# A change to a kernel

A Trainium2 kernel in raw Bass. Each change is traced through the code before it is run; then its result is given, and at the end why.

## The inputs

From the reference program:

~~~python
kernel_name = 'mk_lm_tower_d2_tok_ids1024_r4_66d633'
~~~

The reference program's inputs, by name, type and shape:

~~~text
x: int32 [16, 512]
L0_tok_emb_table: float32 [64, 179]
L0_tok_proj_w: float32 [77, 2112]
L0_tok_proj_b: float32 [77]
L0_tok_window: float32 [64]
L0_attn_Wq: float32 [256, 256]
L0_attn_Wk: float32 [256, 256]
L0_attn_Wv: float32 [256, 256]
L0_attn_Wproj: float32 [256, 256]
L0_attn_lambda_q1: float32 [8]
L0_attn_lambda_k1: float32 [8]
L0_attn_lambda_q2: float32 [8]
L0_attn_lambda_k2: float32 [8]
L0_ffn_gate_w: float32 [256, 32]
L0_ffn_shared_gate_w: float32 [256, 512]
L0_ffn_shared_up_w: float32 [256, 512]
L0_ffn_shared_down_w: float32 [512, 256]
L0_ffn_routed_gate_w: float32 [32, 256, 512]
L0_ffn_routed_up_w: float32 [32, 256, 512]
L0_ffn_routed_down_w: float32 [32, 512, 256]
L1_attn_qkv_w: float32 [768, 256]
L1_attn_qkv_b: float32 [768]
L1_attn_r_w1: float32 [64, 256]
L1_attn_r_b1: float32 [64]
L1_attn_r_w2: float32 [16, 64]
L1_attn_r_b2: float32 [16]
L1_ffn_w_router: float32 [256, 16]
L1_ffn_w_fc: float32 [16, 256, 128]
L1_ffn_w_gate: float32 [16, 256, 128]
L1_ffn_w_proj: float32 [16, 128, 256]
~~~

## The kernel

This version passes the check below. Parts that the changes do not touch are left out, as marked.

~~~python
import itertools
from contextlib import ExitStack
import numpy as np
import concourse.bass as bass
from concourse import mybir
ALU = mybir.AluOpType
ACT = mybir.ActivationFunctionType
AX = mybir.AxisListType
F32 = mybir.dt.float32
BF16 = mybir.dt.bfloat16
I32 = mybir.dt.int32
U32 = mybir.dt.uint32
P = 128
B, T, D = 16, 512, 256
V, D_EMB = 64, 179
D_STFT = D - D_EMB
FRAMES, FREQS, NFFT = 9, 33, 64
TILES = B * T // P
TPB = T // P
# ... lines 20 to 22 left out
class Bufs:
# ... lines 24 to 30 left out
    def sb(self, name, shape, dt=F32):
        return self.ctx.enter_context(self.nc.sbuf_tensor(f"{self.stage}_{name}", shape, dt))
    def ps(self, name, shape, dt=F32):
        return self.ctx.enter_context(self.nc.psum_tensor(f"{self.stage}_{name}", shape, dt))
    def sem(self, name):
        self.sems.append(self.nc.alloc_semaphore(f"{self.stage}_{name}"))
        return self.sems[-1]
def embed_tokens(nc, A, S, H):
    NBT = B * FRAMES
# ... lines 40 to 43 left out
    with ExitStack() as ctx:
# ... lines 45 to 52 left out
        frames = m.sb("frames", [NFFT, NBT, V])
# ... lines 54 to 185 left out
NH, HD = 16, 16
NG = 4
# ... lines 188 to 205 left out
def run_pairs(eng, slot, unrolled=False):
    def pair(j, first, last):
        for half in range(2):
            for g in range(NG):
                left = (1 - half) * NG + NG - 1 - g
# ... lines 211 to 226 left out
def diff_attention(nc, A, S, H):
    NPAIR, VD, GH = 8, 2 * HD, 4
# ... lines 229 to 238 left out
    with ExitStack() as ctx:
        m = Bufs(nc, ctx, "dif")
        wqk, wv, wo = m.sb("wqk", [P, 2, 2 * D]), m.sb("wv", [P, 2, D]), m.sb("wo", [P, 2, D])
        ident, rot = m.sb("ident", [P, P]), m.sb("rot", [P, 2, TPB, HD])
# ... lines 243 to 254 left out
        score, work = m.ps("score", [P, GH, T]), [m.ps(f"work{i}", [P, T]) for i in range(2)]
# ... lines 256 to 292 left out
        def _(dve):
# ... lines 294 to 310 left out
            def finish(at, g):
# ... lines 312 to 321 left out
            def event(key, at, n):
# ... lines 323 to 331 left out
                if key[0] == "O":
                    dve.wait_ge(work_full, full_at(n))
                    hh = H[:, bass.ds(at.b * TPB + 2 * x, 2), :]
# ... lines 335 to 359 left out
            def slot(at, g, left, first):
# ... lines 361 to 382 left out
        def _(pool):
# ... lines 384 to 389 left out
            def mask(at, g, s):
                pool.wait_ge(exp_done, unit(at, g, s) + 2)
                pool.sem_inc(passed, 1)
# ... lines 393 to 401 left out
            def slot(at, g, left, first):
# ... lines 403 to 416 left out
        def _(act):
            def exps(at, g, s):
# ... lines 419 to 421 left out
                nc.scalar.activation(prob[:, s, :, 0:WIDTH[s]], score[:, :, 0:WIDTH[s]], ACT.Exp, scale=HD ** 0.5).then_inc(exp_done, 1)
            def event(key, at, n):
                k, x = n[1] % 2, int(key[-1])
                if key[0] == "X":
                    act.wait_ge(work_full, full_at(n))
                    nc.scalar.activation(xT[:, x, :], work[k][:, :], ACT.Copy).then_inc(work_copied[k], 1)
                if key[0] == "Q":
# ... lines 429 to 431 left out
                    nc.scalar.activation(qk[:, x, :], work[k][:, :], ACT.Copy).then_inc(qk_copied, 1)
                    nc.scalar.activation(sq[:, x, :], work[k][:, :], ACT.Square).then_inc(work_copied[k], 1)
                if key[0] == "F":
                    act.wait_ge(work_full, full_at(n))
                    nc.scalar.activation(turned[:, at.half, x, :], work[k][:, :], ACT.Copy).then_inc(work_copied[k], 1)
            for k in range(2):
                nc.scalar.sem_inc(work_copied[k], 1)
            nc.scalar.sem_inc(exp_done, 1)
# ... lines 440 to 444 left out
            def slot(at, g, left, first):
# ... lines 446 to 451 left out
        def _(pe):
            def event(key, at, n):
# ... lines 454 to 463 left out
                flat = work[k]
# ... lines 465 to 501 left out
            pe.sem_inc(av_done, 3)
# ... lines 503 to 507 left out
            def slot(at, g, left, first):
                for s in range(STEPS_OF_GROUP):
# ... lines 510 to 518 left out
                    if (g, s) == (3, 1) and first_batch(at):
                        for k in range(2):
                            pe.wait_ge(work_copied[k], copied_at((0, START + EVENTS - 4 + k)))
                        pe.sem_inc(work_full, 2)
                        for k in range(2):
                            pe.sem_inc(work_copied[k], 1)
# ... lines 525 to 529 left out
def expert_stream(nc, m, N, I, STEP, *, turn_ready, x_of, place, down_of, mul_ready, mul_also, identT,
                  dve_more, act_first, act_more, pool_prog, sync_prog, finish, prologue_dve, dve_before, peel_first=False, dve_last=lambda dve: None):
# ... lines 532 to 535 left out
    s = {x: m.sem(x) for x in names}
# ... lines 537 to 547 left out
    def _(pe):
        for x, n in (("x_turned", 4), ("gu_full", 1), ("h_turned", 2), ("down_full", 1)):
            pe.sem_inc(s[x], n)
# ... lines 551 to 565 left out
        def turn_h(n, k):
            pe.wait_ge(s["hs_ready"], n + 3)
            pe.wait_ge(s["down_read"], n + 1)
            for c in range(NI):
                mm = nc.tensor.transpose(pD[k][:, c * P:(c + 1) * P], hs[:, k, c * P:(c + 1) * P], identT[:, :])
            mm.then_inc(s["h_turned"], 1)
        def down(n, k, q, i):
            w = down_of(pe, place(pe, n, q, i))
            pe.wait_ge(s["hT_ready"], n + 1)
            for c in range(NI):
                mm = nc.tensor.matmul(pD[k][:, 0:D], hT[:, k, c, :], w(c), start=c == 0, stop=c == NI - 1)
            mm.then_inc(s["down_full"], 1)
        turn(0, 0, 0, 0)
        turn(1, 1, 1, 0)
        multiply(0, 0, place(pe, 0, 0, 0))
        def step(n, k, q, i, left):
            where = place(pe, n + 1, (q + 1) % STEP, i + (q + 1) // STEP) if left >= 1 else None
            if left >= 2:
# ... lines 584 to 590 left out
    def _(act):
        act.sem_inc(s["xT_ready"], 2)
        def copy_x(n, k):
            act.wait_ge(s["x_turned"], n + 5)
            nc.scalar.activation(xT[:, k, :, :], pT[k][:, 0:D].rearrange("p (c t) -> p c t", c=2), ACT.Copy).then_inc(s["xT_ready"], 1)
# ... lines 596 to 599 left out
        def copy_h(n, k):
            act.wait_ge(s["h_turned"], n + 3)
            nc.scalar.activation(hT[:, k, :, :], pD[k][:, 0:NI * P].rearrange("p (c t) -> p c t", c=NI), ACT.Copy).then_inc(s["hT_ready"], 1)
# ... lines 603 to 615 left out
    def _(dve):
        dve.sem_inc(s["hs_ready"], 2)
        dve.sem_inc(s["down_read"], 2)
# ... lines 619 to 641 left out
class Norm:
    def __init__(self, m, of=""):
# ... lines 644 to 647 left out
        self.bn_done, self.aggr_done = m.sem(of + "bn_done"), m.sem(of + "aggr_done")
        self.var_done, self.rstd_ready, self.set = m.sem(of + "var_done"), m.sem(of + "rstd_ready"), m.sem(of + "norm_set")
# ... lines 650 to 652 left out
    def stats(self, nc, dve, H, g, first=0):
        for t in range(TPB):
            nc.vector.bn_stats(self.bn[:, t, :], H[:, bass.ds((first + g) * TPB + t, 1), :].squeeze(1)).then_inc(self.bn_done, 1)
# ... lines 656 to 659 left out
    def power(self, nc, pool, g):
        pool.wait_ge(self.aggr_done, g * TPB + TPB)
        nc.gpsimd.tensor_tensor(self.var[:, :], self.mv[:, :, 1:2].squeeze(2), self.eps[:, :], ALU.add).then_inc(self.var_done, 1)
        pool.wait_ge(self.var_done, g + 1)
        nc.gpsimd.tensor_tensor(self.rstd[:, :], self.var[:, :], self.half_neg[:, :], ALU.pow).then_inc(self.rstd_ready, 1)
    def apply(self, nc, dve, H, g, dst, ready, first=0):
        dve.wait_ge(self.rstd_ready, g + 1)
        for t in range(TPB):
            nc.vector.tensor_scalar(dst(t), H[:, bass.ds((first + g) * TPB + t, 1), :].squeeze(1), self.mv[:, t, 0:1],
                                    self.rstd[:, t:t + 1], ALU.subtract, ALU.mult).then_inc(ready, 1)
E1, I1 = 32, 512
SORT_TILES = 96
RING = 4
def top1_experts(nc, A, S, H, slot):
    with ExitStack() as ctx:
        m = Bufs(nc, ctx, "t1")
        tile_tab = m.sb("tile_tab", [P, 2, SORT_TILES], I32)
        end_tab = m.sb("end_tab", [P, RING + E1], I32)
        ident = m.sb("ident", [P, P])
        rows = m.sb("rows", [P, TILES, D])
# ... lines 680 to 686 stand in the diff
        routed_experts(nc, A, S, tile_tab, end_tab, ident, wgu, wd, xt, o, gu_in, wd_in, x_in)
def shared_expert(nc, A, S, H, rows, ident, slot, tile_tab, end_tab, next_gu, next_down, next_x, gu_in, wd_in, x_in):
    NI = I1 // P
    UNITS = B * NI
    GT = TILES // 4
    SORT = 7 * NI + 2
    SCALE = SORT + 13
    XR = 8
    def routes(i):
        return [b for b in (2 * i + 1, 2 * i + 2) if b < B]
    x_order = [("R", 0), ("F", 0)]
# ... lines 698 to 700 left out
    for i in range(B):
        r = routes(i)
        for n in range(2):
            if n < len(r):
                for c in range(2):
                    x_number["R", r[n], c] = len(x_number)
            if i + 1 < B:
                x_number["F", i + 1, n] = len(x_number)
# ... lines 709 to 720 stand in the diff
        hot = m.sb("hot", [P, TILES, E1], BF16)
        tot, run, flag = (m.sb(x, [P, E1, TILES]) for x in ("tot", "run", "flag"))
        ntile, end, base = m.sb("ntile", [P, E1]), m.sb("end", [P, E1]), m.sb("base", [P, E1])
        tile_f = m.sb("tile_f", [P, SORT_TILES])
        norm = Norm(m)
# ... lines 726 to 728 left out
        names = ("first_in", "loaded", "sort_loaded", "zero_set", "zeroed", "xn_ready", "x_turned", "x_copied", "lg_full", "lg_read", "max_ready",
                 "index_ready", "top_ready", "gate_full", "silu_done", "up_full", "hT_ready", "down_full", "added",
                 "flag_set", "step", "counted", "count_read", "score_ready", "slot_ready", "scaled")
        (first_in, loaded, sort_loaded, zero_set, zeroed, xn_ready, x_turned, x_copied, lg_full, lg_read, max_ready,
         index_ready, top_ready, gate_full, silu_done, up_full, hT_ready, down_full, added,
         flag_set, step, counted, count_read, score_ready, slot_ready, scaled) = (m.sem(x) for x in names)
        scattered = [m.sem(f"scattered{k}") for k in range(XR)]
        block = ctx.enter_context(nc.Block())
        LOADED = 16 * 3
        SUMS_AT = {SORT + 1 + g: g for g in range(4)}
        PRE_AT = {SORT + 8 + g: g for g in range(4)}
        @block.sync
        def _(sp):
            for dst, src in ((ident[:, :], "ident"), (wr[:, :, :], "gate_w")):
# ... lines 743 to 766 stand in the diff
            pool.wait_ge(flag_set, 1)
            nc.gpsimd.memset(flag[:, :, 0:1], 0.0).then_inc(flag_set, 1)
            pool.wait_ge(norm.set, 2)
            for b in range(B):
                norm.power(nc, pool, b)
# ... lines 772 to 785 stand in the diff
                n = x_number[kind, b, c]
                if kind == "R":
                    pe.wait_ge(xn_ready, b * TPB + TPB)
                if n:
                    pe.wait_ge(x_copied, n)
                for t in range(TPB):
                    mm = nc.tensor.transpose(pT[:, t * P:(t + 1) * P], rows[:, b * TPB + t, c * P:(c + 1) * P], ident[:, :])
                mm.then_inc(x_turned, 1)
            def logits(b):
                pe.wait_ge(x_copied, x_number["R", b, 1] + 1)
# ... lines 796 to 817 left out
            def down(u):
                i, c = u // NI, u % NI
                pe.wait_ge(hT_ready, u + 1)
                for t in range(TPB):
                    if c == 0 and i:
                        pe.wait_ge(added, (i - 1) * TPB + t + 1)
                    mm = nc.tensor.matmul(pD[t][:, 0:D], hT[:, u % 3, t * P:(t + 1) * P], wd[:, c, :], start=c == 0, stop=c == NI - 1)
                mm.then_inc(down_full, 1)
# ... lines 826 to 866 left out
        def _(act):
            def copy_x(kind, b, c):
                act.wait_ge(x_turned, x_number[kind, b, c] + 1)
                if kind == "R" and b:
                    act.wait_ge(lg_full, b)
                dst = xr_T[:, c, :] if kind == "R" else xf_T[:, b % 2, c, :]
                nc.scalar.activation(dst, pT[:, :], ACT.Copy).then_inc(x_copied, 1)
            def silu(u):
                act.wait_ge(gate_full, u + 1)
                if u >= 2:
                    act.wait_ge(hT_ready, u - 1)
                nc.scalar.activation(sil[:, u % 2, :], pG[:, :], ACT.Silu).then_inc(silu_done, 1)
# ... lines 879 to 885 stand in the diff
            for u in range(UNITS):
                i, c = u // NI, u % NI
                r = routes(i)
                b = r[c // 2] if c // 2 < len(r) else None
                silu(u)
                if c % 2 == 0 and b is not None:
                    copy_x("R", b, 0)
                    copy_x("R", b, 1)
                if c % 2 and i + 1 < B:
# ... lines 895 to 900 stand in the diff
                    for t in range(4 * (u - SCALE), 4 * (u - SCALE) + 4):
                        scale(t)
        @block.vector
        def _(dve):
# ... lines 905 to 909 left out
            def gated(u):
                dve.wait_ge(silu_done, u + 1)
                dve.wait_ge(up_full, u + 1)
                if u >= 3:
                    dve.wait_ge(down_full, u - 2)
                nc.vector.tensor_tensor(hT[:, u % 3, :], sil[:, u % 2, :], pU[:, :], ALU.mult).then_inc(hT_ready, 1)
            def add(i):
                dve.wait_ge(down_full, i * NI + NI)
                for t in range(TPB):
                    hh = H[:, i * TPB + t, :]
                    nc.vector.tensor_tensor(hh, pD[t][:, 0:D], hh, ALU.add).then_inc(added, 1)
            def apply(b):
                norm.apply(nc, dve, H, b, lambda t: rows[:, b * TPB + t, :], xn_ready)
            def largest(b):
                dve.wait_ge(lg_full, b + 1)
                nc.vector.tensor_copy(lg[:, :, :], pL[:, 0:TPB * E1].rearrange("p (t e) -> p t e", t=TPB)).then_inc(lg_read, 1)
# ... lines 926 to 932 left out
                    nc.vector.max_index(mi[:, t, :], mx[:, t, :], lg[:, t, :]).then_inc(index_ready, 1)
                dve.wait_ge(index_ready, b * TPB + TPB)
                nc.vector.tensor_copy(top[:, b * TPB:(b + 1) * TPB], mx[:, :, 0:1].squeeze(2)).then_inc(top_ready, 1)
                nc.vector.tensor_copy(top_i[:, b * TPB:(b + 1) * TPB], mi[:, :, 0:1].squeeze(2)).then_inc(top_ready, 1)
# ... lines 937 to 943 stand in the diff
                link(nc.vector.tensor_tensor(hot[:, :, :], iota[:, 0:E1].unsqueeze(1).to_broadcast([P, TILES, E1]),
                                             top_i[:, :].unsqueeze(2).to_broadcast([P, TILES, E1]), ALU.is_equal))
                assert n[0] == HOT_STEP
            def read_sums(g):
                dve.wait_ge(counted, g + 1)
                nc.vector.tensor_copy(tot[:, :, g * GT:(g + 1) * GT], pL[:, :].rearrange("p (t e) -> p e t", e=E1)).then_inc(count_read, 1)
# ... lines 950 to 972 left out
            def slots():
                link(nc.vector.tensor_reduce(slot_f[:, :], place, AX.X, ALU.add))
                nc.vector.tensor_copy(slot[:, :], slot_f[:, :]).then_inc(slot_ready, 1)
# ... lines 976 to 1011 left out
            nc.vector.memset(zeros[:, :], 0.0).then_inc(zero_set, 1)
# ... lines 1013 to 1026 left out
                    else:
                        norm.stats(nc, dve, H, coming)
                sort(u)
            add(B - 1)
HOT_STEP = 3
def routed_experts(nc, A, S, tile_tab, end_tab, ident, wgu, wd, xt, o, gu_in, wd_in, x_in):
    with ExitStack() as ctx:
        m = Bufs(nc, ctx, "ro")
# ... lines 1035 to 1041 stand in the diff
            e = pe.value_load(tile_tab[0:1, 0, bass.ds(n, 1)], min_val=0, max_val=E1 - 1)
            r = pe.value_load(tile_tab[0:1, 1, bass.ds(n, 1)], min_val=0, max_val=RING - 1)
            return e, r
        def mul_ready(pe, where):
            e, r = where
            pe.wait_ge(gu_in, e * 16 + 16)
            w = lambda a: (lambda c: wgu[:, bass.ds(r, 1), c, a:a + I1].squeeze(1))
            return w(0), w(I1)
        def down_of(pe, where):
# ... lines 1051 to 1072 stand in the diff
            eng.sem_inc(go, 1)
            eng.wait_ge(arrived, e * 16)
            if src is A["ro_down"]:
# ... lines 1076 to 1100 stand in the diff
        turn = [m.ps(f"turn{c}", [P, T]) for c in range(2)]
        hid, lg = [m.ps(f"hid{k}", [P, T]) for k in range(2)], [m.ps(f"lg{k}", [P, T]) for k in range(2)]
        loaded, added, xn_ready, x_turned, xT_ready = (m.sem(x) for x in ("loaded", "added", "xn_ready", "x_turned", "xT_ready"))
        hid_full, h1_ready, lg_full, r1_ready, r2_ready = (m.sem(x) for x in ("hid_full", "h1_ready", "lg_full", "r1_ready", "r2_ready"))
        r_out, got = [m.sem(f"r_out{k}") for k in range(2)], [m.sem(f"got{r}") for r in range(R)]
        block = ctx.enter_context(nc.Block())
# ... lines 1107 to 1149 stand in the diff
                    norm.apply(nc, dve, H, b, lambda t: xn[:, t, :], xn_ready)
        @block.scalar
        def _(act):
            for s, n in ((xT_ready, 2), (h1_ready, 2), (r1_ready, 2)):
                act.sem_inc(s, n)
            act.wait_ge(loaded, LOADED)
            def copy_x(b, k):
                for c in range(2):
                    act.wait_ge(x_turned, b * 2 + (c + 3))
                    nc.scalar.activation(xT[:, k, c, :], turn[c][:, :], ACT.Copy).then_inc(xT_ready, 1)
            def batch(j, k, more):
# ... lines 1161 to 1168 left out
                act.wait_ge(r_out[k], j * 16 + 16)
                nc.scalar.activation(r2[:, k, :], r1[:, k, :], ACT.Sigmoid).then_inc(r2_ready, 1)
# ... lines 1171 to 1210 left out
PAIR_ROWS = E2 * 2 * CAP
FAR = float(2 * SLOT_ROWS)
ROUTED = 12
def masked_attention(nc, A, S, H, ident, read_slot, weight):
    GH = 4
# ... lines 1216 to 1244 left out
    with ExitStack() as ctx:
        m = Bufs(nc, ctx, "ma")
        wkv, wq = m.sb("wkv", [P, 2, 2 * D]), m.sb("wq", [P, 2, D])
        strict, ones, iota = m.sb("strict", [P, P]), m.sb("ones", [P, P]), m.sb("iota", [P, KEEP])
# ... lines 1249 to 1259 left out
        zeros = m.sb("zeros", [P, D])
        norm = Norm(m)
        wr, lgT = m.sb("wr", [P, 2, 2 * E2]), m.sb("lgT", [P, P])
# ... lines 1263 to 1269 left out
        place = m.sb("place", [P, 2, TPB, E2])
# ... lines 1271 to 1273 left out
        score, sums, gat = m.ps("score", [P, GH, T]), m.ps("sums", [P, T]), m.ps("gat", [P, T])
        work = [m.ps(f"work{k}", [P, T]) for k in range(2)]
        zeroed, scattered, router_in = m.sem("zeroed"), m.sem("scattered"), m.sem("router_in")
        names = ("flag_set", "bf_ready", "rx_ready", "centered", "rexp_done", "link_done", "hot_ready", "tot_ready", "run_ready", "placing", "placed",
                 "slots_ready")
        (flag_set, bf_ready, rx_ready, centered, rexp_done, link_done, hot_ready, tot_ready, run_ready, placing, placed,
         slots_ready) = (m.sem("r_" + x) for x in names)
# ... lines 1281 to 1283 left out
        (loaded, set_, route_in, found, taken, kept_ready, kept_turned, keptT_ready, pos_full, posp_ready,
         xn_ready, work_full, act_emptied, dve_emptied, sel_ready, gat_full, kT_ready, kvraw_ready,
         s1_full, max_ready, s2_full, exp_done, av_done, sum_copied, rden_ready, part_ready) = (m.sem(x) for x in names)
        block = ctx.enter_context(nc.Block())
        LOADED = 16 * 11
        def wait_emptied(eng, key, i):
            n = number[key, i]
            eng.wait_ge(act_emptied if by_act[n] else dve_emptied, emptied[n])
# ... lines 1292 to 1294 left out
        def _(sp):
            for g in range(2):
                sp.dma_start(left_scores[:, g, 0, :], S["route"][g * P:(g + 1) * P, :]).then_inc(route_in, 16)
            for dst, name in ((ident[:, :], "ident"), (wkv[:, :, :], "l1_wkv"), (wq[:, :, :], "l1_wq"), (strict[:, :], "strict"),
                              (ones[:, :], "ones"), (iota[:, :], "iota_keep"), (keep_row[:, :], "keep_row"), (base[:, :], "batch_row")):
                sp.dma_start(dst, A[name]).then_inc(loaded, 16)
            sp.dma_start(e_iota[:, :], A["iota128"][:, 0:E2]).then_inc(loaded, 16)
            sp.wait_ge(set_, 4)
            sp.dma_start(wr[:, :, 0:E2], A["w_router"]).then_inc(router_in, 16)
            sp.dma_start(bkv[:, :], A["l1_bkv"].to_broadcast([P, 2 * D])).then_inc(loaded, 16)
            sp.dma_start(bq[:, :], A["l1_bq"].to_broadcast([P, D])).then_inc(loaded, 16)
            v = S["slots_x"].rearrange("(g p r) d -> g p r d", p=P, r=8)
            for g in range(SLOT_ROWS // (8 * P)):
                sp.dma_start(v[g], zeros[:, :].unsqueeze(1).to_broadcast([P, 8, D])).then_inc(zeroed, 16)
            sp.wait_ge(zeroed, 16 * (SLOT_ROWS // (8 * P)))
        @block.gpsimd
        def _(pool):
            nc.gpsimd.memset(qtok[:, :, :, :, HD:2 * HD], 0.0).then_inc(set_, 1)
            nc.gpsimd.memset(v1[:, :, :, :, HD:2 * HD], 1.0).then_inc(set_, 1)
            nc.gpsimd.memset(zeros[:, :], 0.0).then_inc(set_, 1)
            nc.gpsimd.memset(wr[:, :, :], 0.0).then_inc(set_, 1)
# ... lines 1316 to 1335 left out
            def scatter(b, a, z):
                pool.wait_ge(slots_ready, b + 1)
                rows = (b // 2 + 1) * PAIR_ROWS
# ... lines 1339 to 1367 left out
        def _(pe):
# ... lines 1369 to 1405 left out
            def gather(G):
                b, g = G // NG, G % NG
                if g == 0:
                    wait_emptied(pe, "KV3", b)
                pe.wait_ge(sel_ready, 3 * G + 3)
                if G:
                    pe.wait_ge(kvraw_ready, G)
                for c in (1, 2, 0, 3):
                    lo, w, off = SEL[c]
                    for i in range(GH):
                        h = g * GH + i
                        mm = nc.tensor.matmul(gat[32 * i:32 * i + 32, lo:lo + w], kvtok[:, b % 2, c, h * 32:h * 32 + 32],
                                              sel[:, G % 2, i, off:off + w], start=c == 1, stop=c == 3)
                mm.then_inc(gat_full, 1)
# ... lines 1420 to 1460 left out
                    mm = nc.tensor.transpose(bank("S", G)[:, t * P:(t + 1) * P], sumT[:, G % 2, t * P:(t + 1) * P], ident[:, :])
# ... lines 1462 to 1488 left out
                nc.tensor.transpose(bank("L", b)[:, 0:P], lgT[:, :], ident[:, :]).then_inc(work_full, 1)
# ... lines 1490 to 1580 left out
        def _(dve):
# ... lines 1582 to 1592 left out
            def select(G, c):
# ... lines 1594 to 1596 left out
                if c == 1:
                    out = sel[:, G % 2, :, off:off + 2 * w].rearrange("p h (c k) -> p c h k", c=2)
                    slots = iota[:, :].unsqueeze(1).unsqueeze(1).to_broadcast([P, 2, GH, w])
                    place = posp[:, 1:3, G * GH:(G + 1) * GH].unsqueeze(3).to_broadcast([P, 2, GH, w])
# ... lines 1601 to 1616 left out
            def finish(G):
# ... lines 1618 to 1626 left out
                hh = H[:, b * TPB:(b + 1) * TPB, g * GH * HD:(g + 1) * GH * HD]
# ... lines 1628 to 1652 left out
                nc.vector.tensor_copy(lgs[:, :, :], bank("L", b)[:, 0:P].rearrange("p (t e) -> p t e", e=2 * E2)[:, :, 0:E2]).then_inc(dve_emptied, 1)
# ... lines 1654 to 1889 left out
def top2_experts(nc, A, S, H, ident, read_slot, weight, out):
    N, PAIRS, PT, XT, GR = SLOT_ROWS // P, B // 2, 2 * TPB, 8, 8
# ... lines 1892 to 1894 left out
    with ExitStack() as ctx:
        m = Bufs(nc, ctx, "se")
        wgu, wd = m.sb("wgu", [P, E2, 2, 2 * I2]), m.sb("wd", [P, E2, D])
        wr = m.sb("wr", [P, 2, E2])
        iota, base = m.sb("iota", [P, P]), m.sb("base", [P, TILES])
        strict_f, strict, ones = m.sb("strict_f", [P, P]), m.sb("strict", [P, P], BF16), m.sb("ones", [P, P], BF16)
# ... lines 1901 to 1905 left out
        place, pos, over, row = m.sb("place", [P, 2, PT, E2]), m.sb("pos", [P, 2, PT]), m.sb("over", [P, 2, PT]), m.sb("row", [P, 2, PT])
        own_row = m.sb("own_row", [P, 2, PT])
        write_slot = m.sb("write_slot", [P, 2, TILES], I32)
        xt, o, got_rows = m.sb("xt", [P, XT, D]), m.sb("o", [P, 4, D]), m.sb("got_rows", [P, GR, 2, D])
# ... lines 1910 to 1919 left out
        o_out, w_in = ([m.sem(f"{x}{k}") for k in range(4)] for x in ("o_out", "w_in"))
        x_in, got = [m.sem(f"x_in{k}") for k in range(XT)], [m.sem(f"got{k}") for k in range(GR)]
        xv = S["slots_x"].rearrange("(n p) d -> n p d", p=P)
        yv = S["slots_y"].rearrange("(n p) d -> n p d", p=P)
# ... lines 1924 to 1965 left out
        def _(pool):
# ... lines 1967 to 1974 left out
            def gather(p, a, z):
                if a == 0:
                    for k in range(4):
                        pool.wait_ge(o_out[k], 64 * (p + 1))
                for t in range(p * PT + a, p * PT + z):
                    if t >= GR:
                        pool.wait_ge(summed, 2 * (t - GR + 1))
                    for c in range(2):
                        nc.gpsimd.indirect_dma_start(got_rows[:, t % GR, c, :], None, S["slots_y"][0:(p + 1) * PAIR_ROWS, :],
                                                     bass.IndirectOffsetOnAxis(ap=read_slot[:, c, t:t + 1], axis=0)).then_inc(got[t % GR], 16)
# ... lines 1985 to 2071 left out
        def _(act):
            def copy_row(b, c):
                act.wait_ge(r_turned, 2 * (b - ROUTED) + c + 1)
                nc.scalar.activation(xr_T[:, c, :], pR[:, :], ACT.Copy).then_inc(r_copied, 1)
# ... lines 2076 to 2078 left out
            def copy_x(n):
                act.wait_ge(x_turned, n + 1)
                nc.scalar.activation(xT[:, n % 2, :, :], pT[n % 2][:, 0:D].rearrange("p (c t) -> p c t", c=2), ACT.Copy).then_inc(xT_ready, 1)
# ... lines 2082 to 2084 left out
            def copy_o(n):
                act.wait_ge(down_full, n + 1)
                if n >= 4:
                    act.wait_ge(o_out[n % 4], 16 * (n // 4))
                nc.scalar.activation(o[:, n % 4, :], pD[n % 2][:, 0:D], ACT.Copy).then_inc(o_ready, 1)
            for c in range(4):
                es = slice(c * 4, c * 4 + 4)
                act.dma_start(wgu[:, es, :, :], A["ex_gu"][:, es, :, :]).then_inc(w_in[c], 16)
                act.dma_start(wd[:, es, :], A["ex_down"][:, es, :]).then_inc(w_in[c], 16)
# ... lines 2094 to 2114 left out
        def _(dve):
# ... lines 2116 to 2121 left out
            flat = lambda x: x[:, :, :, :].rearrange("p b e q -> p (b e q)")
# ... lines 2123 to 2148 left out
            def mark_experts(p):
                link(nc.vector.tensor_copy(idx[:, :, :], top_i[:, :, 0:2].rearrange("p t c -> p c t")))
                nc.vector.tensor_tensor(hot[:, :, :, :], iota[:, 0:E2].unsqueeze(1).unsqueeze(1).to_broadcast([P, 2, PT, E2]),
                                        idx[:, :, :].unsqueeze(3).to_broadcast([P, 2, PT, E2]), ALU.is_equal).then_inc(hot_ready, 1)
# ... lines 2153 to 2183 left out
            def add(t):
                dve.wait_ge(got[t % GR], 32 * (t // GR + 1))
# ... lines 2186 to 2190 left out
            def gated(n):
                dve.wait_ge(silu_ready, n + 1)
                if n >= 3:
                    dve.wait_ge(down_full, n - 2)
# ... lines 2195 to 2230 left out
            nc.vector.tensor_copy(strict[:, :], strict_f[:, :]).then_inc(consts_ready, 1)
# ... lines 2232 to 2235 left out
            for n in range(N):
                if n + 2 < N:
                    gated(n + 2)
                for k in range(5, 19):
                    p = pair_at(n, k)
                    if p is not None:
                        ahead(p, k)
                t = summed_tile(n)
                if t is not None:
                    add(t)
# ... lines 2246 to 2252 stand in the diff
    S = {name: nc.dram_tensor(f"scratch_{name}", shape, dt).ap() for name, shape, dt in SCRATCH}
    with nc.sbuf_tensor("hidden", [P, TILES, D], F32) as H:
        embed_tokens(nc, A, S, H)
# ... lines 2256 to 2262 stand in the diff
                top2_experts(nc, A, S, H, ident, read_slot, weight, out)
def shape_constants():
    import numpy as np
    n = np.arange(NFFT)[:, None] * np.arange(FREQS)[None, :] * (2 * np.pi / NFFT)
    dft = np.concatenate([np.cos(n), -np.sin(n)], 1).astype(np.float32)
    coord = np.clip((np.arange(T) + np.float32(0.5)) * (FRAMES / T) - 0.5, 0, FRAMES - 1).astype(np.float32)
    i0 = np.floor(coord).astype(np.int32)
    i1 = np.minimum(i0 + 1, FRAMES - 1)
# ... lines 2271 to 2282 left out
    return {
        "dft": dft, "interp": interp, "rot": rot,
        "iota_v": np.tile(np.arange(V, dtype=np.float32), (P, 1)),
        "iota128": np.tile(np.arange(P, dtype=np.float32), (P, 1)),
        "k128": np.tile(np.arange(P, dtype=np.float32) * P, (P, 1)),
        "batch_row": np.tile((np.arange(TILES) // (2 * TPB) * (2 * E2 * CAP) + np.arange(TILES) // TPB % 2 * CAP).astype(np.float32), (P, 1)),
# ... lines 2289 to 2293 left out
        "iota_keep": np.tile(np.arange(1, KEEP + 1, dtype=np.float32), (P, 1)),
        "keep_row": np.stack([k % 32 != HD, k % 32 == HD], 1).astype(np.float32),
    }
def layout(inputs):
    import numpy as np
    x = {k: np.asarray(v) for k, v in inputs.items()}
    L = shape_constants()
    ids = x["x"].astype(np.int32, copy=False)
    half = NFFT // 2
    padded = np.pad(ids, ((0, 0), (half, half)), mode="reflect")
    L["ids"] = ids
    L["frame_ids"] = padded.reshape(B * FRAMES, NFFT).T
# ... lines 2306 to 2311 stand in the diff
    L["wv"], L["wo"] = rows(x["L0_attn_Wv"].T), rows(x["L0_attn_Wproj"].T)
    L["lambdas"] = np.stack([x["L0_attn_lambda_q1"], x["L0_attn_lambda_k1"], x["L0_attn_lambda_q2"],
                             x["L0_attn_lambda_k2"]]).reshape(2, 2, 8)
    L["gate_w"], L["sh_gate"] = rows(x["L0_ffn_gate_w"]), rows(x["L0_ffn_shared_gate_w"])
    L["sh_up"], L["sh_down"] = rows(x["L0_ffn_shared_up_w"]), x["L0_ffn_shared_down_w"].reshape(4, P, D).transpose(1, 0, 2)
    gu = np.concatenate([x["L0_ffn_routed_gate_w"], x["L0_ffn_routed_up_w"]], 2)
    L["ro_gu"] = gu.reshape(32, 2, P, 1024).transpose(0, 2, 1, 3)
    L["ro_down"] = x["L0_ffn_routed_down_w"].reshape(32, 4, P, D).transpose(0, 2, 1, 3)
    L["r_w1"], L["r_w2"] = rows(x["L1_attn_r_w1"].T), np.pad(x["L1_attn_r_w2"].T, ((0, 0), (0, P - 16)))
# ... lines 2321 to 2344 left out
~~~

## The check

Each version is built for the chip and then run in the instruction-level simulator with its race detector on. The run must end, and the outputs must be finite and agree with the reference within bounds. A version can fail by a data race, a semaphore race, a deadlock, NaN or inf, wrong values, a read of memory that it has not written, or a refusal by the build. The simulator fills memory that was never written with NaN and refuses most reads of bytes that still belong to an earlier tile.

## Change 1, to the kernel above

~~~diff
--- before.py
+++ after.py
@@ -680,7 +680,7 @@
         flat = lambda a, z: rows[:, a:z, :].rearrange("p t d -> p (t d)")
         wgu = flat(0, 32).rearrange("p (r c i) -> p r c i", r=RING, c=2)
         wd = flat(32, 48).rearrange("p (r j d) -> p r j d", r=RING, d=D)
-        xt, o = rows[:, 48:52, :], rows[:, 52:56, :]
+        xt, o = flat(48, 53)[:, 0:4 * (D + 1)].rearrange("p (k d) -> p k d", d=D + 1), rows[:, 56:60, :]
         gu_in, wd_in = m.sem("gu_in"), m.sem("wd_in")
         x_in = [m.sem(f"x_in{k}") for k in range(4)]
         shared_expert(nc, A, S, H, rows, ident, slot, tile_tab, end_tab, wgu, wd, xt, gu_in, wd_in, x_in)
@@ -709,12 +709,12 @@
     with ExitStack() as ctx:
         m = Bufs(nc, ctx, "sh")
         wg, wu, wd = m.sb("wg", [P, 2, I1]), m.sb("wu", [P, 2, I1]), m.sb("wd", [P, NI, D])
-        wr, zeros = m.sb("wr", [P, 2, E1]), m.sb("zeros", [P, D])
+        wr, zeros = m.sb("wr", [P, 2, E1]), m.sb("zeros", [P, D + 1])
         xr_T, xf_T = m.sb("xr_T", [P, 2, T]), m.sb("xf_T", [P, 2, 2, T])
         sil, hT = m.sb("sil", [P, 2, T]), m.sb("hT", [P, 3, T])
         lg, mx, mi = m.sb("lg", [P, TPB, E1]), m.sb("mx", [P, TPB, 8]), m.sb("mi", [P, TPB, 8], U32)
         top, top_i = m.sb("top", [P, TILES]), m.sb("top_i", [P, TILES])
-        scaled_rows = m.sb("scaled_rows", [P, XR, D])
+        scaled_rows, row_number = m.sb("scaled_rows", [P, XR, D + 1]), m.sb("row_number", [P, TILES])
         iota, k128, strict_f = m.sb("iota", [P, P]), m.sb("k128", [P, TILES]), m.sb("strict_f", [P, P])
         strict, ones = m.sb("strict", [P, P], BF16), m.sb("ones", [P, P], BF16)
         score, slot_f = m.sb("score", [P, TILES]), m.sb("slot_f", [P, TILES])
@@ -743,24 +743,27 @@
                 sp.dma_start(dst, A[src]).then_inc(first_in, 16)
             for dst, src in ((wg, "sh_gate"), (wu, "sh_up"), (wd, "sh_down")):
                 sp.dma_start(dst[:, :, :], A[src]).then_inc(loaded, 16)
-            for dst, src in ((iota[:, :], A["iota128"]), (k128[:, :], A["k128"][:, 0:TILES]), (strict_f[:, :], A["strict"])):
+            for dst, src in ((iota[:, :], A["iota128"]), (k128[:, :], A["k128"][:, 0:TILES]), (strict_f[:, :], A["strict"]), (row_number[:, :], A["row_number"])):
                 sp.dma_start(dst, src).then_inc(sort_loaded, 16)
             sp.wait_ge(zero_set, 1)
             v = S["sorted_x"].rearrange("(g p r) d -> g p r d", p=P, r=8)
             for g in range(SORT_TILES // 8):
-                sp.dma_start(v[g], zeros[:, :].unsqueeze(1).to_broadcast([P, 8, D])).then_inc(zeroed, 16)
-            sp.wait_ge(scaled, 48)
+                sp.dma_start(v[g], zeros[:, :].unsqueeze(1).to_broadcast([P, 8, D + 1])).then_inc(zeroed, 16)
+            sp.wait_ge(scaled, 96)
             sp.wait_ge(x_turned, x_number["F", 11, 1] + 1)
             for e in range(RING):
                 sp.dma_start(next_gu[:, e, :, :], A["ro_gu"][e]).then_inc(gu_in, 16)
-            sp.wait_ge(scaled, TILES)
+            sp.wait_ge(scaled, 2 * TILES)
             sp.wait_ge(x_turned, x_number["F", B - 1, 1] + 1)
+            for e in range(RING):
+                sp.dma_start(next_down[:, e, :, :], A["ro_down"][e]).then_inc(wd_in, 16)
             for k in range(XR):
                 sp.wait_ge(scattered[k], 16 * (TILES // XR))
             xv = S["sorted_x"].rearrange("(n p) d -> n p d", p=P)
             for k in range(4):
                 sp.dma_start(next_x[:, k, :], xv[k]).then_inc(x_in[k], 16)
             sp.wait_ge(gu_in, 16 * RING)
+            sp.wait_ge(wd_in, 16 * RING)
         @block.gpsimd
         def _(pool):
             nc.gpsimd.memset(flag[:, :, :], 1.0).then_inc(flag_set, 1)
@@ -772,14 +775,11 @@
             pool.wait_ge(zeroed, 16 * (SORT_TILES // 8))
             pool.wait_ge(slot_ready, 1)
             for t in range(TILES):
-                pool.wait_ge(scaled, t + 1)
+                pool.wait_ge(scaled, 2 * t + 2)
                 nc.gpsimd.indirect_dma_start(S["sorted_x"], bass.IndirectOffsetOnAxis(ap=slot[:, t:t + 1], axis=0),
                                              scaled_rows[:, t % XR, :], None).then_inc(scattered[t % XR], 16)
-            for e in range(RING):
-                nc.gpsimd.dma_start(next_down[:, e, :, :], A["ro_down"][e]).then_inc(wd_in, 16)
             for k in range(XR):
                 pool.wait_ge(scattered[k], 16 * (TILES // XR))
-            pool.wait_ge(wd_in, 16 * RING)
         @block.tensor
         def _(pe):
             def turn(kind, b, c):
@@ -879,7 +879,8 @@
             def scale(t):
                 if t >= XR:
                     act.wait_ge(scattered[t % XR], 16 * (t // XR))
-                nc.scalar.activation(scaled_rows[:, t % XR, :], rows[:, t, :], ACT.Copy, scale=score[:, t:t + 1]).then_inc(scaled, 1)
+                nc.scalar.activation(scaled_rows[:, t % XR, 0:D], rows[:, t, :], ACT.Copy, scale=score[:, t:t + 1]).then_inc(scaled, 1)
+                nc.scalar.activation(scaled_rows[:, t % XR, D:D + 1], row_number[:, t:t + 1], ACT.Copy).then_inc(scaled, 1)
             for kind, b in x_order:
                 for c in range(2):
                     copy_x(kind, b, c)
@@ -895,6 +896,7 @@
                     copy_x("F", i + 1, c // 2)
                 if u == SORT + 2:
                     act.wait_ge(top_ready, 2 * B)
+                    act.wait_ge(sort_loaded, 64)
                     nc.scalar.activation(score[:, :], top[:, :], ACT.Sigmoid).then_inc(score_ready, 1)
                     act.wait_ge(score_ready, 1)
                 if 0 <= u - SCALE < 16:
@@ -937,7 +939,7 @@
             flat = lambda x: x[:, :, :].rearrange("p e t -> p (e t)")
             place = tot[:, :, :].rearrange("p e t -> p (e t)").rearrange("p (t e) -> p t e", e=E1)
             def mark_experts():
-                dve.wait_ge(sort_loaded, 48)
+                dve.wait_ge(sort_loaded, 64)
                 link(nc.vector.tensor_copy(strict[:, :], strict_f[:, :]))
                 link(nc.vector.memset(ones[:, :], 1.0))
                 dve.wait_ge(top_ready, 2 * B)
@@ -1035,7 +1037,7 @@
         gu_go, wd_go = m.sem("gu_go"), m.sem("wd_go")
         o_ready, o_out = m.sem("o_ready"), [m.sem(f"o_out{k}") for k in range(4)]
         xv = S["sorted_x"].rearrange("(n p) d -> n p d", p=P)
-        yv = S["sorted_y"].rearrange("(n p) d -> n p d", p=P)
+        token_row, row_ready, o_free = m.sb("token_row", [P, 4], I32), m.sem("row_ready"), m.sem("o_free")
         def turn_ready(pe, n, q, i):
             pe.wait_ge(x_in[q], i * 16 + 16)
         def place(pe, n, q, i):
@@ -1051,22 +1053,18 @@
             e, r = where
             pe.wait_ge(wd_in, e * 16 + 16)
             return lambda c: wd[:, bass.ds(r, 1), c, :].squeeze(1)
+        def read_rows(dve, n, q, i, left, s):
+            dve.wait_ge(x_in[q], i * 16 + 16)
+            dve.wait_ge(o_free, n + 1)
+            nc.vector.tensor_copy(token_row[:, q:q + 1], xt[:, q, D:D + 1]).then_inc(row_ready, 1)
         def finish(dve, n, k, q, i, left, s, pD):
             dve.wait_ge(s["down_full"], n + 2)
-            dve.wait_ge(o_out[q], i * 16 + 16)
             nc.vector.tensor_copy(o[:, q, :], pD[k][:, 0:D]).then_inc(s["down_read"], 1)
-        def act_first(act, s):
-            for k in range(4):
-                act.sem_inc(o_out[k], 16)
         def act_more(act, n, k, q, i, left, s):
             if left == 4:
                 act.wait_ge(s["x_turned"], n + 5)
+                act.wait_ge(row_ready, n + 1)
                 act.dma_start(xt[:, q, :], xv[bass.ds(n + 4, 1)].squeeze(0)).then_inc(x_in[q], 16)
-            act.wait_ge(s["down_read"], n + 3)
-            act.dma_start(yv[bass.ds(n, 1)].squeeze(0), o[:, q, :]).then_inc(o_out[q], 16)
-            if left == 0:
-                for k in range(4):
-                    act.wait_ge(o_out[k], 16 * (SORT_TILES // 4) + 16)
         def load_expert(eng, e, k, dst, src, arrived, used, go):
             gone = eng.value_load(end_tab[0:1, bass.ds(e, 1)], min_val=0, max_val=SORT_TILES)
             eng.wait_ge(used, gone + 1)
@@ -1076,25 +1074,35 @@
                 eng.sem_inc(go, 1)
             eng.dma_start(dst[:, k, :, :], src[bass.ds(e, 1)].squeeze(0)).then_inc(arrived, 16)
         def pool_prog(pool, s):
-            with pool.Fori(1, E1 // RING) as i:
-                for k in range(RING):
-                    load_expert(pool, i * RING + k, k, wd, A["ro_down"], wd_in, s["down_full"], wd_go)
+            pool.sem_inc(o_free, 4)
+            for n in range(SORT_TILES):
+                q = n % 4
+                pool.wait_ge(row_ready, n + 1)
+                pool.wait_ge(s["down_read"], n + 3)
+                nc.gpsimd.indirect_dma_start(S["token_y"], bass.IndirectOffsetOnAxis(ap=token_row[:, q:q + 1], axis=0),
+                                             o[:, q, :], None).then_inc(o_out[q], 16)
+                if n >= 2:
+                    pool.wait_ge(o_out[(n - 2) % 4], 16 * ((n - 2) // 4) + 16)
+                    pool.sem_inc(o_free, 1)
+            for q in range(4):
+                pool.wait_ge(o_out[q], 16 * (SORT_TILES // 4))
         def sync_prog(sp, s, steps):
             with sp.Fori(1, E1 // RING) as i:
                 for k in range(RING):
                     load_expert(sp, i * RING + k, k, wgu, A["ro_gu"], gu_in, s["gu_full"], gu_go)
+                    load_expert(sp, i * RING + k, k, wd, A["ro_down"], wd_in, s["down_full"], wd_go)
         expert_stream(nc, m, SORT_TILES, I1, 4, turn_ready=turn_ready, x_of=lambda n, q, c: xt[:, q, c * P:(c + 1) * P],
                       mul_ready=mul_ready, down_of=down_of, place=place, mul_also=lambda *a: None, identT=ident,
-                      dve_more=lambda *a: None, act_first=act_first, act_more=act_more, pool_prog=pool_prog,
-                      sync_prog=sync_prog, finish=finish, prologue_dve=lambda dve: None, dve_before=lambda *a: None)
+                      dve_more=lambda *a: None, act_first=lambda *a: None, act_more=act_more, pool_prog=pool_prog,
+                      sync_prog=sync_prog, finish=finish, prologue_dve=lambda dve: None, dve_before=read_rows)
 KEEP = 204
-def routing_scores(nc, A, S, H, slot):
+def routing_scores(nc, A, S, H):
     HID = 64
-    R = 2 * TPB
+    R = 4
     with ExitStack() as ctx:
         m = Bufs(nc, ctx, "rs")
         w1, w2, b1, b2, ident = m.sb("w1", [P, 2, HID]), m.sb("w2", [HID, P]), m.sb("b1", [HID, 1]), m.sb("b2", [NH, 1]), m.sb("ident", [P, P])
-        rows = m.sb("rows", [P, R, D])
+        rows = m.sb("rows", [P, R, TPB, D])
         xn, xT = m.sb("xn", [P, TPB, D]), m.sb("xT", [P, 2, 2, T])
         h1, r1, r2 = m.sb("h1", [HID, 2, T]), m.sb("r1", [NH, 2, T]), m.sb("r2", [NH, 2, T])
         norm = Norm(m)
@@ -1107,43 +1115,43 @@
         LOADED = 16 * 5
         @block.sync
         def _(sp):
+            yv = S["token_y"][1:1 + TILES * P, :].rearrange("(b t p) d -> b p t d", t=TPB, p=P)
+            def load_rows(b):
+                if b >= R:
+                    sp.wait_ge(added, b - R + 1)
+                sp.dma_start(rows[:, b % R, :, :], yv[b]).then_inc(got[b % R], 16)
+            load_rows(0)
+            load_rows(1)
             for dst, name in ((w1[:, :, :], "r_w1"), (w2[:, :], "r_w2"), (b1[:, :], "r_b1"), (b2[:, :], "r_b2"), (ident[:, :], "ident")):
                 sp.dma_start(dst, A[name]).then_inc(loaded, 16)
+            load_rows(2)
+            load_rows(3)
             for k in range(2):
                 sp.sem_inc(r_out[k], 16)
             rv = S["route"].rearrange("(b h) t -> b h t", h=NH)
-            with sp.Fori(0, B // 2) as j:
-                for k in range(2):
-                    sp.wait_ge(r2_ready, j * 2 + k + 1)
-                    sp.dma_start(rv[bass.ds(j * 2 + k, 1)].squeeze(0), r2[:, k, :]).then_inc(r_out[k], 16)
+            for b in range(B):
+                sp.wait_ge(r2_ready, b + 1)
+                sp.dma_start(rv[b], r2[:, b % 2, :]).then_inc(r_out[b % 2], 16)
+                if b + R < B:
+                    load_rows(b + R)
             for k in range(2):
                 sp.wait_ge(r_out[k], 16 * (B // 2 + 1))
         @block.gpsimd
         def _(pool):
-            def gather(b):
-                for t in range(b * TPB, (b + 1) * TPB):
-                    if t >= R:
-                        pool.wait_ge(added, t - R + 1)
-                    nc.gpsimd.indirect_dma_start(rows[:, t % R, :], None, S["sorted_y"],
-                                                 bass.IndirectOffsetOnAxis(ap=slot[:, t:t + 1], axis=0)).then_inc(got[t % R], 16)
-            gather(0)
             pool.wait_ge(norm.set, 2)
             for b in range(B):
-                if b + 1 < B:
-                    gather(b + 1)
                 norm.power(nc, pool, b)
         @block.vector
         def _(dve):
             norm.constants(nc)
             dve.sem_inc(x_turned, 2)
-            with dve.Fori(0, B // 2) as j:
-                for k in range(2):
-                    b = j * 2 + k
-                    for t in range(TPB):
-                        hh = H[:, bass.ds(b * TPB + t, 1), :].squeeze(1)
-                        dve.wait_ge(got[k * TPB + t], j * 16 + 16)
-                        nc.vector.tensor_tensor(hh, hh, rows[:, k * TPB + t, :], ALU.add).then_inc(added, 1)
-                    dve.wait_ge(added, b * TPB + TPB)
+            with dve.Fori(0, B // R) as j:
+                for k in range(R):
+                    b = j * R + k
+                    hh = H[:, bass.ds(b * TPB, TPB), :]
+                    dve.wait_ge(got[k], j * 16 + 16)
+                    nc.vector.tensor_tensor(hh, hh, rows[:, k, :, :], ALU.add).then_inc(added, 1)
+                    dve.wait_ge(added, b + 1)
                     nc.vector.memset(norm.pause[:, :], 0.0)
                     norm.stats(nc, dve, H, b)
                     dve.wait_ge(x_turned, b * 2 + 2)
@@ -2246,7 +2254,7 @@
             for t in rest:
                 add(t)
 DISPATCH = 18
-SCRATCH = [("frames", [B * FRAMES, D_STFT], F32), ("sorted_x", [SORT_TILES * P, D], F32), ("sorted_y", [SORT_TILES * P, D], F32),
+SCRATCH = [("frames", [B * FRAMES, D_STFT], F32), ("sorted_x", [SORT_TILES * P, D + 1], F32), ("token_y", [1 + TILES * P, D], F32),
            ("slots_x", [SLOT_ROWS, D], F32), ("slots_y", [SLOT_ROWS, D], F32),
            ("route", [B * NH, T], F32)]
 def build(nc, A, out):
@@ -2256,7 +2264,7 @@
         diff_attention(nc, A, S, H)
         with nc.sbuf_tensor("slot", [P, TILES], I32) as slot:
             top1_experts(nc, A, S, H, slot)
-            routing_scores(nc, A, S, H, slot)
+            routing_scores(nc, A, S, H)
         with nc.sbuf_tensor("read_slot", [P, 2, TILES], I32) as read_slot, nc.sbuf_tensor("weight", [P, 2, TILES], F32) as weight:
             with nc.sbuf_tensor("l1_ident", [P, P], F32) as ident:
                 masked_attention(nc, A, S, H, ident, read_slot, weight)
@@ -2306,6 +2314,7 @@
     L["window"] = x["L0_tok_window"][:, None]
     L["tok_proj_w"] = x["L0_tok_proj_w"].reshape(D_STFT, FREQS, V).transpose(2, 1, 0)
     L["proj_b"] = x["L0_tok_proj_b"][None, :]
+    L["row_number"] = (np.arange(TILES)[None, :] * P + np.arange(P)[:, None] + 1).astype(np.float32)
     L["emb"] = x["L0_tok_emb_table"]
     rows = lambda w: w.reshape(2, P, -1).transpose(1, 0, 2)
     L["wqk"] = rows(np.concatenate([x["L0_attn_Wq"].T, x["L0_attn_Wk"].T], 1))
~~~

### Trace

1. Hunks in order.
- `xt` becomes four slots of 257 floats carved from `flat(48, 53)`; `o` moves to `rows[:, 56:60, :]`.
- `zeros` and `scaled_rows` gain one column; `row_number` [P, 64] is new.
- SP in the shared expert: a fourth `sort_loaded` load, wider zeroing, `scaled` thresholds doubled, `next_down` loads moved here from Pool.
- Pool: waits `scaled` at `2 * t + 2`; its weight loads and `wd_in` wait go.
- Scalar: a second activation in `scale`, and a wait `sort_loaded, 64`; `mark_experts` waits 64 too.
- Routed stream: `token_row`, `row_ready`, `o_free`; new `read_rows`; `finish` and `act_more` lose their output parts; Pool scatters to `token_y`; SP loads both weight sets.
- `routing_scores`: batch loads of `token_y` by SP, R = 4, `added` counts batches.
- Scratch shapes, the call signature, and the `row_number` input change.

2. Carving. `flat(48, 53)` has 1280 floats and 4 * 257 = 1028 are taken, so `xt` covers rows 48 to 51 and four floats of row 52. `wd` is rows 32 to 47 (4 * 4 * 256 = 4096 floats). `o` is rows 56 to 59. The three are disjoint. The load into `xt` follows `scaled, 2 * TILES` and the last F transpose, so row 52 has no reader left.

3. Space in the shared expert is close to the limit. Outside: H 65536, rows 65536, slot 256, tile_tab 768, end_tab 144, ident 512 give 132752. Inside: weights 12288, wr 256, zeros 1028, xr_T 4096, xf_T 8192, sil 4096, hT 6144, lg/mx/mi 768, top and top_i 512, scaled_rows 8224, row_number 256, iota/k128/strict_f 1280, strict and ones 512, score and slot_f 512, hot 4096, tot/run/flag 24576, ntile/end/base 384, tile_f 384 give 77604. The sum is 210356 before the norm's small buffers, against about 208 KiB. Lines 726 to 728 are left out, but the growth is only 4 + 32 + 256 = 292 bytes. It fits on what is printed.

4. Does the row number reach the scatter intact? `row_number` is written by the fourth load; `act.wait_ge(sort_loaded, 64)` at u = SORT + 2 precedes the first `scale` at SCALE = SORT + 13. For t = 0 the increments bring `scaled` to 2 and Pool waits 2; t = 8 first waits `scattered[0]` 16; t = 63 reaches 128 and Pool waits 128. Scalar runs in order and both increments come from activations on one FIFO engine, so 2t + 2 means both writes are complete. The copy has no scale, so 1 to 8192 stays exact in fp32.

5. Early weight loads. `scaled, 96` is 48 tiles, which frees rows 0 to 47 for scale reads, and F of batch 11 covers transposes through row 47. `gu_in` targets rows 0 to 31. `next_down` waits for 128. Both reach 64 and SP waits both before the block ends.

6. Zeroing writes 257 columns, from a memset over `zeros[:, :]` whole. Padding rows therefore carry row number 0. Pool waits `zeroed` before any scatter, so the zeros cannot land late.

7. Routed stream, o and token_row reuse. `o_free` starts at 4. `read_rows` for n = 0..3 needs 1..4 and passes. For n = 4 it needs 5: Pool at n = 2 waits `o_out[0]` 16 and increments, so scatter 0 is finished. In general o_free of m + 1 means scatters through m - 4 are complete. At n = 95, 96 needs 92 increments, scatters 0 to 91. Slot q of both buffers is free. `o_out` no longer has its seed of 16: thresholds `16 * ((n - 2) // 4) + 16` give 16 for n = 2 and 384 for n = 95 (tile 93, 23 * 16 + 16). The final waits of 384 match 24 scatters per slot.

8. Reader order. Pool waits `row_ready` n + 1 and `down_read` n + 3 (seed 2), so both operands exist. The Scalar reload of slot q waits `row_ready` n + 1 as well as `x_turned`, which closes the overwrite of column D. DVE reads it after `x_in[q]` i * 16 + 16. The fp32 to int32 copy is SBUF to SBUF and legal. The call of `dve_before` lies in lines left out, so its argument list, and its place ahead of `finish`, are not visible; `read_rows` takes six arguments.

9. Can the new waits circle? read_rows(n) needs scatter n - 4, which needs finish(n - 4), earlier on DVE. Scalar needs row_ready of n, not of n + 4. No cycle there.

10. SP now alternates gu(e), wd(e). wd(e) waits `down_full` past the last tile of expert e - 4, and gu(e + 1) follows it. If tensor work multiplies tile n + 1 before down(n), a cycle needs tile n + 1 to belong to e + 1 or later while n belongs to e - 4: four consecutive empty experts. With an ordinary spread of 8192 tokens over 32 experts, the next tile's expert was loaded already. Before the first tile, `gone` is 0 for leading empty experts, so nothing blocks. The exact order in `step` is left out; the risk remains data dependent.

11. Row 0 of `token_y`. A partly filled tile names row 0 repeatedly, and tiles n - 1 and n can be in flight together. The Trainium skill, "DMA: Bandwidth & Descriptors", says duplicate destinations in one scatter keep one writer, and nothing orders separate DMAs. Is the loser's data ever wanted? `S["token_y"][1:1 + TILES * P, :]` skips row 0, so no value depends on it. Each real index 1 to 8192 appears once and the scratch has 8193 rows, so it is in bounds and fully written. Whether the detector counts the overlapping discard writes is open; the kernel already keeps up to eight scatters on `sorted_x` in flight from this queue with the whole tensor as destination.

12. `routing_scores`. Row (b * 4 + t) * 128 + p + 1 lands in `rows[p, b % 4, t]`, matching H[p, b * 4 + t]. Loads 0 to 3 run free; load 4 waits `added` 1, issued after r2_ready 1; load 15 waits 12. `got[k]` is waited at j * 16 + 16 with j to 3. One load per slot is in flight because the reload follows the add. r2_ready for b needs rows up to those of b + 1 at most, and SP has issued the loads through b + 3 by then, so SP does not starve DVE. Fori of B // R = 4 with four bodies covers 16 batches; stats follow `added, b + 1`. `rows` grows to 16 KiB in a stage with ample room. `slot` is unused there, consistent with the call.

13. `token_y` reads come in a later block, after Pool's final `o_out` waits, so the data has landed.

14. Weighing. No certain fault follows. Possible ones, in order: overlapping row 0 scatters seen as a race, then the SP cycle with four adjacent empty experts. The riskiest new access is the write of `o` and `token_row` against in-flight scatters, closed by `dve.wait_ge(o_free, n + 1)`. The forecast is a pass.

Verdict before the run: it passes the check (chance of passing: 72 in 100).

### Result

The version deadlocked.

~~~text
DeadlockException: Deadlock detected!
simulate(): machine quiescent with 5 timeline(s) still parked — deadlock:
  Core 0: SP waits for PE, PE waits for SP.
  The program has branches, so an instruction said to be still to come may never run.
  Core 0: SP is stuck at I-12703 (EventSemaphore, just before kernel.py:1075): ro_down_full (Sem122) is 20 and must be >= 21. PE I-10878 (Matmult, kernel.py:576) adds 1 on each pass of its loop, and PE is stuck in that loop at I-11187; 7 more instructions would add to it.
  Core 0: PE is stuck at I-11187 (RegisterAlu, just before kernel.py:564): t1_gu_in (Sem100) is 240 and must be >= 256. SP I-12596 (DMACopy, kernel.py:1075) adds 16 on each pass of its loop, and SP is stuck in that loop at I-12703; 3 more instructions would add to it.
  Core 0: DVE is stuck at I-11853 (EventSemaphore, just before kernel.py:623): ro_silu_ready (Sem118) is 20 and must be >= 21. ACT I-11710 (Activation, kernel.py:599) adds 1 on each pass of its loop, and ACT is stuck in that loop at I-11765; 6 more instructions would add to it.
  Core 0: PL is stuck at I-12023 (RegisterMove, just before kernel.py:1082): ro_down_read (Sem123) is 21 and must be >= 22. DVE I-11826 (TensorCopy, kernel.py:1062) adds 1 on each pass of its loop, and DVE is stuck in that loop at I-11853; 7 more instructions would add to it.
  Core 0: ACT is stuck at I-11765 (EventSemaphore, just before kernel.py:599): ro_gu_full (Sem117) is 21 and must be >= 22. PE I-10814 (Matmult, kernel.py:564) adds 1 on each pass of its loop, and PE is stuck in that loop at I-11187; 6 more instructions would add to it.
~~~

## Trying a fix

Step 10 found this. SP waits `ro_down_full` 21 before wd(14), so gu(15) never goes out; PE waits `t1_gu_in` 256 for expert 15 before down(19). Experts 11 to 14 are empty. Loads of empty experts must stop waiting, landing in a spare slot nobody needs.

~~~diff
--- before.py
+++ after.py
@@ -680,6 +680,6 @@
         flat = lambda a, z: rows[:, a:z, :].rearrange("p t d -> p (t d)")
         wgu = flat(0, 32).rearrange("p (r c i) -> p r c i", r=RING, c=2)
-        wd = flat(32, 48).rearrange("p (r j d) -> p r j d", r=RING, d=D)
-        xt, o = flat(48, 53)[:, 0:4 * (D + 1)].rearrange("p (k d) -> p k d", d=D + 1), rows[:, 56:60, :]
+        wd = flat(32, 52).rearrange("p (r j d) -> p r j d", r=RING + 1, d=D)
+        xt, o = flat(52, 57)[:, 0:4 * (D + 1)].rearrange("p (k d) -> p k d", d=D + 1), rows[:, 60:64, :]
         gu_in, wd_in = m.sem("gu_in"), m.sem("wd_in")
         x_in = [m.sem(f"x_in{k}") for k in range(4)]
@@ -1039,4 +1039,16 @@
         xv = S["sorted_x"].rearrange("(n p) d -> n p d", p=P)
         token_row, row_ready, o_free = m.sb("token_row", [P, 4], I32), m.sem("row_ready"), m.sem("o_free")
+        wd_tab, tabled = m.sb("wd_tab", [P, 4, E1], I32), m.sem("tabled")
+        def down_table(dve):
+            empty, held, gone, room = (wd_tab[0:1, x, RING:E1] for x in range(4))
+            before = end_tab[0:1, RING:E1]
+            by_slot = lambda x, k: x.rearrange("p (i k) -> p i k", k=RING)[:, :, k:k + 1].squeeze(2)
+            nc.vector.tensor_tensor(empty, end_tab[0:1, 2 * RING:RING + E1], end_tab[0:1, 2 * RING - 1:RING + E1 - 1], ALU.is_equal).then_inc(tabled, 1)
+            dve.wait_ge(tabled, 1)
+            nc.vector.tensor_tensor(held, before, empty, ALU.mult).then_inc(tabled, 1)
+            for k in range(RING):
+                nc.vector.tensor_scalar(by_slot(room, k), by_slot(empty, k), float(RING - k), float(k), ALU.mult, ALU.add).then_inc(tabled, 1)
+            dve.wait_ge(tabled, RING + 2)
+            nc.vector.tensor_tensor(gone, before, held, ALU.subtract).then_inc(tabled, 1)
         def turn_ready(pe, n, q, i):
             pe.wait_ge(x_in[q], i * 16 + 16)
@@ -1067,5 +1079,7 @@
                 act.dma_start(xt[:, q, :], xv[bass.ds(n + 4, 1)].squeeze(0)).then_inc(x_in[q], 16)
         def load_expert(eng, e, k, dst, src, arrived, used, go):
-            gone = eng.value_load(end_tab[0:1, bass.ds(e, 1)], min_val=0, max_val=SORT_TILES)
+            is_down = src is A["ro_down"]
+            gone_at = wd_tab[0:1, 2, bass.ds(e, 1)] if is_down else end_tab[0:1, bass.ds(e, 1)]
+            gone = eng.value_load(gone_at, min_val=0, max_val=SORT_TILES)
             eng.wait_ge(used, gone + 1)
             eng.sem_inc(go, 1)
@@ -1073,5 +1087,10 @@
             if src is A["ro_down"]:
                 eng.sem_inc(go, 1)
-            eng.dma_start(dst[:, k, :, :], src[bass.ds(e, 1)].squeeze(0)).then_inc(arrived, 16)
+            if is_down:
+                r = eng.value_load(wd_tab[0:1, 3, bass.ds(e, 1)], min_val=0, max_val=RING)
+                room = dst[:, bass.ds(r, 1), :, :].squeeze(1)
+            else:
+                room = dst[:, k, :, :]
+            eng.dma_start(room, src[bass.ds(e, 1)].squeeze(0)).then_inc(arrived, 16)
         def pool_prog(pool, s):
             pool.sem_inc(o_free, 4)
@@ -1088,4 +1107,5 @@
                 pool.wait_ge(o_out[q], 16 * (SORT_TILES // 4))
         def sync_prog(sp, s, steps):
+            sp.wait_ge(tabled, RING + 3)
             with sp.Fori(1, E1 // RING) as i:
                 for k in range(RING):
@@ -1095,5 +1115,5 @@
                       mul_ready=mul_ready, down_of=down_of, place=place, mul_also=lambda *a: None, identT=ident,
                       dve_more=lambda *a: None, act_first=lambda *a: None, act_more=act_more, pool_prog=pool_prog,
-                      sync_prog=sync_prog, finish=finish, prologue_dve=lambda dve: None, dve_before=read_rows)
+                      sync_prog=sync_prog, finish=finish, prologue_dve=down_table, dve_before=read_rows)
 KEEP = 204
 def routing_scores(nc, A, S, H):
~~~

An empty expert now waits `down_full` 1, its seed, and loads into slot 4; a filled expert before expert b waits only for finished tiles. Rows 32 to 51, 52 to 56 and 60 to 63 stay disjoint, and `tabled` reaches 7. Risks are the left-out call of `prologue_dve`, the likely layout of `end_tab`, a DMA into a register-chosen SBUF slot, SP's registers, and row 0 of `token_y`, which the deadlock may have hidden. Chance of passing: 62 in 100.

The patched version failed with a data race.

~~~text
RaceCondition: Single-core race (core 0)
WRITE(scratch_token_y) without proper synchronization with prior op WRITE(scratch_token_y) that updates ro_o_out1 to 80, but this WRITE only waited on ro_o_out1 >= 64 since its last clear or decrement (67 increments before that are not counted). Both are SDMA packets (numbered per (queue, engine) ring, over the whole run, in the order their producers registered them): prior is packets on SWDGE queue 0 (qPoolDynamic) engines 4,5,6,7,8,9,10,11,12,13,14,15 (#81 on engine 0); current is packets on SWDGE queue 0 (qPoolDynamic) engines 3,4,5,6,7,8,9,10,11,12,13,14,15 (#83 on engine 0): the two DMAs  [cut]
[cut]
~~~

### A second try, on top of the first

The first fault is gone: no wait is stuck, and a race it hid shows. `ro_o_out1` at 80 is the fifth scatter from slot 1, tile 17. Pool has only seen 64, tile 13, through the wait made at n = 15. The wait for tile 17 follows scatter 19, so scatter 18 or 19 is the current write. Real row numbers are unique; padding rows all carry 0, so overlapping scatters of two part-filled tiles both write row 0 of `token_y`. The partial engine lists fit that; the rest of the message is cut. `token_row` copies column D unchanged and sets this off. Three scatters can be in flight, and `o_free` keeps n behind n - 4. A discard row per slot cures it and keeps the overlap that a wait would end: real numbers start at 4, padding takes q.

~~~diff
--- before.py
+++ after.py
@@ -1069,5 +1069,5 @@
             dve.wait_ge(x_in[q], i * 16 + 16)
             dve.wait_ge(o_free, n + 1)
-            nc.vector.tensor_copy(token_row[:, q:q + 1], xt[:, q, D:D + 1]).then_inc(row_ready, 1)
+            nc.vector.tensor_scalar(token_row[:, q:q + 1], xt[:, q, D:D + 1], float(q), 0.0, ALU.max, ALU.add).then_inc(row_ready, 1)
         def finish(dve, n, k, q, i, left, s, pD):
             dve.wait_ge(s["down_full"], n + 2)
@@ -1136,5 +1136,5 @@
         @block.sync
         def _(sp):
-            yv = S["token_y"][1:1 + TILES * P, :].rearrange("(b t p) d -> b p t d", t=TPB, p=P)
+            yv = S["token_y"][4:4 + TILES * P, :].rearrange("(b t p) d -> b p t d", t=TPB, p=P)
             def load_rows(b):
                 if b >= R:
@@ -2275,5 +2275,5 @@
                 add(t)
 DISPATCH = 18
-SCRATCH = [("frames", [B * FRAMES, D_STFT], F32), ("sorted_x", [SORT_TILES * P, D + 1], F32), ("token_y", [1 + TILES * P, D], F32),
+SCRATCH = [("frames", [B * FRAMES, D_STFT], F32), ("sorted_x", [SORT_TILES * P, D + 1], F32), ("token_y", [4 + TILES * P, D], F32),
            ("slots_x", [SLOT_ROWS, D], F32), ("slots_y", [SLOT_ROWS, D], F32),
            ("route", [B * NH, T], F32)]
@@ -2335,5 +2335,5 @@
     L["tok_proj_w"] = x["L0_tok_proj_w"].reshape(D_STFT, FREQS, V).transpose(2, 1, 0)
     L["proj_b"] = x["L0_tok_proj_b"][None, :]
-    L["row_number"] = (np.arange(TILES)[None, :] * P + np.arange(P)[:, None] + 1).astype(np.float32)
+    L["row_number"] = (np.arange(TILES)[None, :] * P + np.arange(P)[:, None] + 4).astype(np.float32)
     L["emb"] = x["L0_tok_emb_table"]
     rows = lambda w: w.reshape(2, P, -1).transpose(1, 0, 2)
~~~

Scatters from different slots now share no row: numbers run 4 to 8195 in 8196 rows, and padding takes rows 0 to 3 by slot. Two scatters of one slot are kept apart by `o_free`. `max` with q leaves real numbers exact. Repeats within one scatter remain, only in discard rows, and likely passed in earlier tiles. The risk is a later fault in the rest of the run, in the reads of `token_y` or in the slot-4 loads. Chance of passing: 77 in 100.

The patched version passed the check.

The pass confirms both patches together on this routing; the patched version was not run on a chip. Both faults are cured. The first patch adds only the waits for its table, and the second adds no order. Rows for `xt` and `o` moved, and empty experts still cost a load, into slot 4. The layout of `end_tab` and the call of `prologue_dve` were guessed at left-out lines.

## Why change 1 failed

The rule is that a queue issues in order, so a wait on a later stage must not stand ahead of a load that an earlier stage needs before that later stage can finish. It comes from `sync_prog`, where the `wd` load waits on `down_full` ahead of the next `wgu` load. Before the change Pool issued the `wd` loads, so SP could go on to the next filled expert's `wgu`. A chip would hang too on this routing, since the cycle lies in the program's own waits.

The second rule is one of the check: two scatters that no wait orders must not write the same row, even one that nothing reads. Padding rows in part-filled tiles all carried row number 0. Before the change `act_more` stored each tile to its own rows of `sorted_y`, padding included.

The trace in hindsight. Step 10 derived the exact cycle, then set it aside with "With an ordinary spread of 8192 tokens over 32 experts, the next tile's expert was loaded already". That spread was assumed. No printed line keeps an expert non-empty. The code showed both loads on one SP queue, and `step` fetching `place(pe, n + 1, ...)` while `multiply(0, 0, ...)` precedes all steps. The removed Pool loop showed what had kept the two waits independent.

Step 14 ranked the row 0 overlap above this cycle, and both were faults: the race showed once the cycle was cured. Step 11 answered that no value depends on row 0, but the check forbids the unordered writes themselves. Its comparison with `sorted_x` does not carry over, because those scatters are meant for distinct rows. It also names only tiles n - 1 and n, while three scatters can be in flight. The patched version keeps that overlap and gives padding a discard row per slot.

Step 9 leaves out a wait: the `o_free` count of n + 1 is raised in Pool's iteration n - 2, after scatter n - 2 is issued, so `read_rows(n)` needs `finish` of n - 2 and not only of n - 4. The reported cycle does not run through it.

To carry over. When loads that wait on two different consumer stages are merged onto one in-order queue, check whether the later-stage wait can stand in front of a load that the earlier stage needs. Test it with empty groups as long as the ring, unless the code rules them out. Keep scatters in flight together from writing discarded rows to the same place, for example by giving those rows separate places or by ordering the scatters with a wait, since the check reports a race on unread data too.
